# First-trip peeling of the loops that store the normalised transpose and compute the QKV projections

A Trainium2 kernel in raw Bass, reviewed for correctness before it was run.

## The reference

~~~python
import numpy as np
import jax
import jax.numpy as jnp
def _softmax(x, axis=-1):
    return jax.nn.softmax(x, axis=axis)
def _gelu(x):
    return jax.nn.gelu(x, approximate=True)
def _silu(x):
    return jax.nn.silu(x)
def _sigmoid(x):
    return jax.nn.sigmoid(x)
def _layernorm(x, axis=-1, eps=1e-05):
    m = jnp.mean(x, axis=axis, keepdims=True)
    v = jnp.var(x, axis=axis, keepdims=True)
    return (x - m) / jnp.sqrt(v + eps)
def _scatter_add(tgt, idx, src, axis=0):
    return tgt.at[idx].add(src)
def _segment_sum(src, seg, n):
    return jax.ops.segment_sum(src, seg, n)
kernel_name = 'mk_macaron_d1_jaxref_r8_10a83b'
def setup_inputs(seed: int=0):
    np.random.seed(seed)
    _w = jnp.asarray
    def _L0_attn_setup():
        import jax, jax.numpy as jnp
        import numpy as np
        D_MODEL = 128
        N_HEADS = 16
        HEAD_DIM = D_MODEL // N_HEADS
        MAX_LEN = 256
        BATCH = 2
        SEQ = 256
        key = jax.random.key(seed)
        ks = jax.random.split(key, 10)
        s = 1.0 / np.sqrt(D_MODEL)
        inp = {'x': jax.random.normal(ks[0], (BATCH, SEQ, D_MODEL), dtype=jnp.float32), 'Wq': jax.random.uniform(ks[1], (D_MODEL, D_MODEL), jnp.float32, -s, s), 'bq': jax.random.uniform(ks[2], (D_MODEL,), jnp.float32, -s, s), 'Wk': jax.random.uniform(ks[3], (D_MODEL, D_MODEL), jnp.float32, -s, s), 'bk': jax.random.uniform(ks[4], (D_MODEL,), jnp.float32, -s, s), 'Wv': jax.random.uniform(ks[5], (D_MODEL, D_MODEL), jnp.float32, -s, s), 'bv': jax.random.uniform(ks[6], (D_MODEL,), jnp.float32, -s, s), 'Wo': jax.random.uniform(ks[7], (D_MODEL, D_MODEL), jnp.float32, -s, s), 'bo': jax.random.uniform(ks[8], (D_MODEL,), jnp.float32, -s, s), 'rel_emb': jax.random.normal(ks[9], (MAX_LEN * 2 - 1, HEAD_DIM), dtype=jnp.float32)}
        return inp
    _L0_attn_in = _L0_attn_setup()
    def _L0_ffn_setup():
        import jax, jax.numpy as jnp
        import numpy as np
        LN_EPS = 1e-05
        def _swiglu(h, w_gate_up, w_down):
            gu = h @ w_gate_up.T
            gate, up = jnp.split(gu, 2, axis=-1)
            return jax.nn.silu(gate) * up @ w_down.T
        key = jax.random.key(seed)
        ks = jax.random.split(key, 6)
        d_model, d_ff, E = (128, 512, 8)
        shared_d_ff = d_ff // 4
        routed_d_ff = d_ff - shared_d_ff
        B, S = (4, 256)
        x = jax.random.normal(ks[0], (B, S, d_model), dtype=jnp.float32)
        ln_gamma = jnp.ones((d_model,), jnp.float32)
        ln_beta = jnp.zeros((d_model,), jnp.float32)
        router_w = jax.random.normal(ks[1], (E, d_model), jnp.float32) * 0.02
        gate_up_w = jax.random.normal(ks[2], (E, 2 * routed_d_ff, d_model), jnp.float32) * (1.0 / np.sqrt(d_model))
        down_w = jax.random.normal(ks[3], (E, d_model, routed_d_ff), jnp.float32) * (1.0 / np.sqrt(routed_d_ff))
        shared_gate_up_w = jax.random.normal(ks[4], (2 * shared_d_ff, d_model), jnp.float32) * (1.0 / np.sqrt(d_model))
        shared_down_w = jax.random.normal(ks[5], (d_model, shared_d_ff), jnp.float32) * (1.0 / np.sqrt(shared_d_ff))
        return dict(x=x, ln_gamma=ln_gamma, ln_beta=ln_beta, router_w=router_w, gate_up_w=gate_up_w, down_w=down_w, shared_gate_up_w=shared_gate_up_w, shared_down_w=shared_down_w)
    _L0_ffn_in = _L0_ffn_setup()
    _d = {'L0_attn_x': _L0_attn_in['x'], 'L0_attn_Wq': _L0_attn_in['Wq'], 'L0_attn_bq': _L0_attn_in['bq'], 'L0_attn_Wk': _L0_attn_in['Wk'], 'L0_attn_bk': _L0_attn_in['bk'], 'L0_attn_Wv': _L0_attn_in['Wv'], 'L0_attn_bv': _L0_attn_in['bv'], 'L0_attn_Wo': _L0_attn_in['Wo'], 'L0_attn_bo': _L0_attn_in['bo'], 'L0_attn_rel_emb': _L0_attn_in['rel_emb'], 'L0_ffn_ln_gamma': _L0_ffn_in['ln_gamma'], 'L0_ffn_ln_beta': _L0_ffn_in['ln_beta'], 'L0_ffn_router_w': _L0_ffn_in['router_w'], 'L0_ffn_gate_up_w': _L0_ffn_in['gate_up_w'], 'L0_ffn_down_w': _L0_ffn_in['down_w'], 'L0_ffn_shared_gate_up_w': _L0_ffn_in['shared_gate_up_w'], 'L0_ffn_shared_down_w': _L0_ffn_in['shared_down_w']}
    _x0 = _d['L0_attn_x']
    _d['L0_attn_x'] = jax.random.normal(jax.random.fold_in(jax.random.key(seed), 1), (16, 512, 128), dtype=_x0.dtype)
    del _x0
    return _d
def reference(L0_attn_x, L0_attn_Wq, L0_attn_bq, L0_attn_Wk, L0_attn_bk, L0_attn_Wv, L0_attn_bv, L0_attn_Wo, L0_attn_bo, L0_attn_rel_emb, L0_ffn_ln_gamma, L0_ffn_ln_beta, L0_ffn_router_w, L0_ffn_gate_up_w, L0_ffn_down_w, L0_ffn_shared_gate_up_w, L0_ffn_shared_down_w):
    def _L0_attn_ref(x, Wq, bq, Wk, bk, Wv, bv, Wo, bo, rel_emb):
        import jax, jax.numpy as jnp
        import numpy as np
        D_MODEL = 128
        N_HEADS = 16
        HEAD_DIM = D_MODEL // N_HEADS
        MAX_LEN = 256
        BATCH = 2
        SEQ = 256
        B, L, _ = x.shape
        def lin(x, W, b):
            return jnp.einsum('bld,ed->ble', x, W) + b
        def split_heads(t):
            return t.reshape(B, L, N_HEADS, HEAD_DIM).transpose(0, 2, 1, 3)
        q = split_heads(lin(x, Wq, bq))
        k = split_heads(lin(x, Wk, bk))
        v = split_heads(lin(x, Wv, bv))
        r = jnp.arange(L)
        idx = r[None, :] - r[:, None] + (MAX_LEN - 1)
        rel = rel_emb[idx]
        qk = jnp.einsum('bhld,bhrd->bhlr', q, k) / np.sqrt(HEAD_DIM)
        qk = qk + jnp.einsum('bhld,lrd->bhlr', q, rel)
        att = jax.nn.softmax(qk, axis=-1)
        out = jnp.einsum('bhlr,bhrd->bhld', att, v)
        out = out.transpose(0, 2, 1, 3).reshape(B, L, D_MODEL)
        return lin(out, Wo, bo)
    def _L0_ffn_ref(x, ln_gamma, ln_beta, router_w, gate_up_w, down_w, shared_gate_up_w, shared_down_w):
        import jax, jax.numpy as jnp
        import numpy as np
        LN_EPS = 1e-05
        def _swiglu(h, w_gate_up, w_down):
            gu = h @ w_gate_up.T
            gate, up = jnp.split(gu, 2, axis=-1)
            return jax.nn.silu(gate) * up @ w_down.T
        B, S, D = x.shape
        E = router_w.shape[0]
        top_k = 2
        xt = x.reshape(-1, D)
        mu = jnp.mean(xt, axis=-1, keepdims=True)
        var = jnp.mean(jnp.square(xt - mu), axis=-1, keepdims=True)
        normed = (xt - mu) * jax.lax.rsqrt(var + LN_EPS) * ln_gamma + ln_beta
        logits = normed.astype(jnp.float32) @ router_w.T
        probs = jax.nn.softmax(logits, axis=-1)
        top_v, top_i = jax.lax.top_k(probs, top_k)
        gates = jax.nn.softmax(top_v, axis=-1)
        comb = jnp.sum(jax.nn.one_hot(top_i, E, dtype=gates.dtype) * gates[..., None], axis=1)
        out = jnp.zeros_like(normed)
        for e in range(E):
            y = _swiglu(normed, gate_up_w[e], down_w[e])
            out = out + comb[:, e, None] * y
        out = out + _swiglu(normed, shared_gate_up_w, shared_down_w)
        return out.reshape(B, S, D)
    x = L0_attn_x
    x = x + 0.5 * _L0_ffn_ref(_layernorm(x, axis=-1), L0_ffn_ln_gamma, L0_ffn_ln_beta, L0_ffn_router_w, L0_ffn_gate_up_w, L0_ffn_down_w, L0_ffn_shared_gate_up_w, L0_ffn_shared_down_w)
    x = x + _L0_attn_ref(_layernorm(x, axis=-1), L0_attn_Wq, L0_attn_bq, L0_attn_Wk, L0_attn_bk, L0_attn_Wv, L0_attn_bv, L0_attn_Wo, L0_attn_bo, L0_attn_rel_emb)
    x = x + 0.5 * _L0_ffn_ref(_layernorm(x, axis=-1), L0_ffn_ln_gamma, L0_ffn_ln_beta, L0_ffn_router_w, L0_ffn_gate_up_w, L0_ffn_down_w, L0_ffn_shared_gate_up_w, L0_ffn_shared_down_w)
    return x
_drawn_inputs = setup_inputs
def setup_inputs(seed=0):
    import zlib
    import numpy as np
    out = dict(_drawn_inputs(seed))
    spreads = {'L0_ffn_ln_gamma': (1.0, 0.2), 'L0_ffn_ln_beta': (0.0, 0.1)}
    factors = {'L0_attn_bq': 3.994, 'L0_attn_bk': 8.0}
    for name, (base, spread) in spreads.items():
        noise = np.random.default_rng([zlib.crc32(name.encode()), seed]).standard_normal(out[name].shape)
        drawn = base * np.exp(spread * noise) if base else spread * noise
        out[name] = jnp.asarray(drawn.astype(out[name].dtype))
    for name, factor in factors.items():
        out[name] = (out[name] * factor).astype(out[name].dtype)
    return out
~~~

## The kernel before

This version passed the check below.

Parts that the change does not touch are left out, as marked.

~~~python
from contextlib import ExitStack
import numpy as np
import concourse.bass as bass
from concourse import mybir
F32 = mybir.dt.float32
F32R = mybir.dt.float32r
ALU = mybir.AluOpType
ACT = mybir.ActivationFunctionType
AX = mybir.AxisListType.X
P = 128
D = 128
B, L = 16, 512
TOK = B * L
NT = TOK // P
JT = L // P
E, FF, SFF = 8, 384, 128
FC = FF // P
H, HD = 16, 8
MAXLEN = 256
LN_EPS = 1e-5
A8 = 8
NQ = L // A8
GT = 16
NG = NQ // GT
RELW = L + NQ - 1
KEYS32 = L // 32
REC = 2 * L + 2 * L + L
def slot_free(i, n, k):
    return i * n + max(k - 1, 0)
def snapped(eng, *values):
    for v in values:
        if not isinstance(v, int):
            eng.compute_val(v)
    return values
class Sems:
    def __init__(self, nc, ctx, prefix):
        self.nc, self.ctx, self.prefix, self.made = nc, ctx, prefix, {}
    def __call__(self, name):
        if name not in self.made:
            self.made[name] = self.ctx.enter_context(self.nc.semaphore(f"{self.prefix}_{name}"))
        return self.made[name]
def build(nc, T):
    with ExitStack() as top:
        def sb(ctx, name, shape, dt=F32):
            return ctx.enter_context(nc.sbuf_tensor(name, shape, dt))
        def ps(ctx, name, shape):
            return ctx.enter_context(nc.psum_tensor(name, shape, F32))
        def dram(name, shape):
            return nc.dram_tensor(name, shape, F32).ap()
        XR = sb(top, "residual", [P, NT, D])
# ... lines 51 to 53 left out
        bet = sb(top, "beta_col", [P, 1])
        xn_t = dram("normed_T", [P, TOK])
        rec = dram("qkv_record", [B, P, REC])
        qd = dram("q_by_query", [B, 2, A8, P, NQ])
        rsd = dram("row_sums", [B * NG, P, GT])
        otd = dram("attn_out_T", [B, P, L])
        with nc.semaphore("load_in") as s_in, nc.semaphore("load_c") as s_c, nc.Block() as block:
# ... lines 61 to 75 left out
        def ln_phase(tag, XN, times):
            with ExitStack() as c:
                S = Sems(nc, c, tag)
# ... lines 79 to 86 left out
                def _(dve):
                    for k in range(times):
                        src = XR if k == 0 else XN
                        with dve.Fori(0, NT // 4) as i:
                            for j in range(4):
                                nc.vector.bn_stats(st[:, bass.ds(4 * i + j, 1), :].rearrange("p a b -> p (a b)"),
                                                   src[:, bass.ds(4 * i + j, 1), :].rearrange("p a b -> p (a b)")
                                                   ).then_inc(S(f"st{k}"), 1)
                        dve.wait_ge(S(f"st{k}"), NT)
                        for n in range(NT):
                            nc.vector.bn_aggr(mv[:, n, :], st[:, n, :]).then_inc(S(f"mv{k}"), 1)
                        dve.wait_ge(S(f"rs{k}"), 1)
                        with dve.Fori(0, NT // 4) as i:
                            for j in range(4):
                                t = 4 * i + j
                                nc.vector.tensor_scalar(XN[:, bass.ds(t, 1), :], src[:, bass.ds(t, 1), :],
                                                        mv[:, bass.ds(t, 1), 0], rs[:, bass.ds(t, 1)],
                                                        ALU.subtract, ALU.mult).then_inc(S(f"xn{k}"), 1)
                        dve.wait_ge(S(f"xn{k}"), NT)
                @block.gpsimd
                def _(pool):
                    for k in range(times):
                        pool.wait_ge(S(f"mv{k}"), NT)
                        nc.gpsimd.tensor_scalar(ve[:], mv[:, :, 1], LN_EPS, None, ALU.add).then_inc(S(f"ve{k}"), 1)
                        pool.wait_ge(S(f"ve{k}"), 1)
                        nc.gpsimd.tensor_tensor(rs[:], ve[:], mhalf[:], ALU.pow).then_inc(S(f"rs{k}"), 1)
        def ffn(tag, outer):
            with ExitStack() as c:
                comb = sb(c, tag + "_comb", [P, NT, E])
                with ExitStack() as c2:
                    XN = sb(c2, tag + "_XN", [P, NT, D])
                    ln_phase(tag + "ln", XN, 2)
                    LG = sb(c2, tag + "_logits", [P, NT, E])
                    rT = sb(c2, tag + "_routerT", [P, E])
                    w8 = sb(c2, tag + "_w8", [P, E])
                    nT = [sb(c2, f"{tag}_nT{q}", [P, L]) for q in range(2)]
                    XNs = [sb(c2, f"{tag}_XNs{q}", [P, JT, D]) for q in range(2)]
                    with ExitStack() as c3:
                        psT = [ps(c3, f"{tag}_psT{q}", [P, L]) for q in range(2)]
                        psL = [ps(c3, f"{tag}_psL{q}", [P, L]) for q in range(2)]
                        S = Sems(nc, c3, tag + "tr")
                        s_w, s_tp, s_nT, s_lg, s_lgc, s_st = (S(x) for x in ("w", "tp", "nT", "lg", "lgc", "st"))
                        block = c3.enter_context(nc.Block())
                        NB = NT // JT
                        @block.sync
                        def _(sp):
                            sp.dma_start(rT[:], T["routerT"]).then_inc(s_w, 16)
                            sp.dma_start(w8[:], T["w8"]).then_inc(s_w, 16)
                            with sp.Fori(0, NB // 2) as i2:
                                for q in range(2):
                                    done, stored = snapped(sp, i2 * 2 + q + 1, 16 * (i2 * 2 + q))
                                    sp.wait_ge(s_nT, done)
                                    sp.wait_ge(s_st, stored)
                                    sp.dma_start(xn_t[:, bass.ds((i2 * 2 + q) * L, L)], nT[q][:]).then_inc(s_st, 16)
                            sp.wait_ge(s_w, 32)
                            sp.wait_ge(s_st, 16 * NB)
                        @block.tensor
                        def _(pe):
                            pe.wait_ge(s_w, 32)
                            def block_(i, q, first):
                                if not first:
                                    pe.wait_ge(s_nT, i - 1)
                                for j in range(JT):
                                    m = nc.tensor.transpose(psT[q][:, j * P:(j + 1) * P], XNs[q][:, j, :], ident[:])
                                m.then_inc(s_tp, 1)
                                pe.wait_ge(s_nT, i + 1)
                                if not first:
                                    pe.wait_ge(s_lgc, i - 1)
                                for j in range(JT):
                                    m = nc.tensor.matmul(psL[q][:, j * E:(j + 1) * E], nT[q][:, j * P:(j + 1) * P],
                                                         rT[:], start=True, stop=True)
                                m.then_inc(s_lg, 1)
                            for q in range(2):
                                pe.wait_ge(S("xs"), q + 1)
                                block_(q, q, True)
                            with pe.Fori(1, NB // 2) as i2:
                                for q in range(2):
                                    pe.wait_ge(S("xs"), i2 * 2 + q + 1)
                                    block_(i2 * 2 + q, q, False)
                        @block.vector
                        def _(dve):
                            def stage(i, q, first):
                                if not first:
                                    dve.wait_ge(s_tp, i - 1)
                                nc.vector.tensor_copy(XNs[q][:], XN[:, bass.ds(i * JT, JT), :]).then_inc(S("xs"), 1)
                            for q in range(2):
                                stage(q, q, True)
                            with dve.Fori(1, NB // 2) as i2:
                                for q in range(2):
                                    stage(i2 * 2 + q, q, False)
                        @block.scalar
                        def _(act):
                            def evac(i, q, first):
                                act.wait_ge(s_tp, i + 1)
                                if not first:
                                    act.wait_ge(s_st, 16 * (i - 1))
                                    act.wait_ge(s_lg, i - 1)
                                nc.scalar.activation(nT[q][:], psT[q][:], ACT.Identity, bias=bet[:], scale=gam[:]
                                                     ).then_inc(s_nT, 1)
                                act.wait_ge(s_lg, i + 1)
                                nc.scalar.activation(LG[:, bass.ds(i * JT, JT), :],
                                                     psL[q][:, 0:JT * E].rearrange("p (j e) -> p j e", e=E),
                                                     ACT.Copy).then_inc(s_lgc, 1)
                            for q in range(2):
                                evac(q, q, True)
                            with act.Fori(1, NB // 2) as i2:
                                for q in range(2):
                                    evac(i2 * 2 + q, q, False)
                    with ExitStack() as c3:
                        S = Sems(nc, c3, tag + "rt")
# ... lines 197 to 244 left out
                with ExitStack() as c3:
                    NC_ = 1 + E * FC
# ... lines 247 to 249 left out
                    nin = sb(c3, tag + "_nin", [P, L])
                    nT = sb(c3, tag + "_nTe", [P, L])
                    sg = [sb(c3, f"{tag}_sg{q}", [P, L]) for q in range(2)]
                    h = [sb(c3, f"{tag}_h{q}", [P, L]) for q in range(2)]
# ... lines 254 to 257 left out
                    S = Sems(nc, c3, tag + "ex")
                    s_w, s_ld, s_nT, s_gu, s_sg, s_h, s_dn, s_ac, s_x = (
                        S(x) for x in ("w", "ld", "nT", "gu", "sg", "h", "dn", "ac", "x"))
                    block = c3.enter_context(nc.Block())
                    expert_of = [0] + [1 + k // FC for k in range(E * FC)]
                    last_of = [k == NC_ - 1 or expert_of[k + 1] != expert_of[k] for k in range(NC_)]
                    first_of = [k == 0 or expert_of[k - 1] != expert_of[k] for k in range(NC_)]
                    NE = 1 + E
                    @block.sync
                    def _(sp):
                        sp.dma_start(Wg[:], T["WgT"]).then_inc(s_w, 16)
                        sp.dma_start(Wu[:], T["WuT"]).then_inc(s_w, 16)
                        sp.dma_start(Wd[:], T["WdT"]).then_inc(s_w, 16)
                        sp.dma_start(nin[:], xn_t[:, 0:L]).then_inc(s_ld, 16)
                        with sp.Fori(1, B) as i:
                            sp.wait_ge(s_nT, i)
                            sp.dma_start(nin[:], xn_t[:, bass.ds(i * L, L)]).then_inc(s_ld, 16)
                    @block.scalar
                    def _(act):
                        def blk(i, first):
                            act.wait_ge(s_ld, 16 * i + 16)
                            if not first:
                                act.wait_ge(s_gu, i * NC_)
                            nc.scalar.activation(nT[:], nin[:], ACT.Copy).then_inc(s_nT, 1)
                            for k in range(NC_):
                                act.wait_ge(s_gu, i * NC_ + k + 1)
                                if k >= 2 or not first:
                                    act.wait_ge(s_h, slot_free(i, NC_, k))
                                q = k % 2
                                nc.scalar.activation(sg[q][:], psG[q][:], ACT.Silu).then_inc(s_sg, 1)
                        blk(0, True)
                        with act.Fori(1, B) as i:
                            blk(i, False)
                    @block.vector
                    def _(dve):
                        def blk(i, first):
                            for k in range(NC_):
                                q = k % 2
                                dve.wait_ge(s_sg, i * NC_ + k + 1)
                                if k >= 2 or not first:
                                    dve.wait_ge(s_dn, slot_free(i, NC_, k))
                                nc.vector.tensor_tensor(h[q][:], psU[q][:], sg[q][:], ALU.mult).then_inc(s_h, 1)
                                if k >= 1 and last_of[k - 1]:
                                    add(i, expert_of[k - 1], k - 1)
                            add(i, NE - 1, NC_ - 1)
                            dve.wait_ge(s_ac, (i + 1) * NE * JT)
                            x = XR[:, bass.ds(i * JT, JT), :]
                            nc.vector.scalar_tensor_tensor(out=x, in0=acc[:], scalar=0.5, in1=x,
                                                           op0=ALU.mult, op1=ALU.add).then_inc(s_x, 1)
                            dve.wait_ge(s_x, i + 1)
                        def add(i, e, k):
# ... lines 309 to 311 left out
                            for j in range(JT):
                                if e == 0:
                                    ins = nc.vector.tensor_copy(acc[:, j, :], psD[0][:, j, :])
                                else:
                                    ins = nc.vector.scalar_tensor_tensor(
                                        out=acc[:, j, :], in0=psD[e % 2][:, j, :],
                                        scalar=comb[:, bass.ds(i * JT + j, 1), e - 1], in1=acc[:, j, :],
                                        op0=ALU.mult, op1=ALU.add)
                                ins.then_inc(s_ac, 1)
                        blk(0, True)
                        with dve.Fori(1, B) as i:
                            blk(i, False)
                    @block.tensor
                    def _(pe):
                        pe.wait_ge(s_w, 48)
                        def blk(i, first):
                            pe.wait_ge(s_nT, i + 1)
                            def gate_up(k):
                                q = k % 2
                                if k >= 2 or not first:
                                    pe.wait_ge(s_h, slot_free(i, NC_, k))
                                nc.tensor.matmul(psG[q][:], Wg[:, k, :], nT[:], start=True, stop=True)
                                nc.tensor.matmul(psU[q][:], Wu[:, k, :], nT[:], start=True, stop=True).then_inc(s_gu, 1)
                            def down(k):
                                e = expert_of[k]
                                pe.wait_ge(s_h, i * NC_ + k + 1)
                                if first_of[k] and (e >= 2 or not first):
                                    pe.wait_ge(s_ac, slot_free(i, NE, e) * JT)
                                for j in range(JT):
                                    m = nc.tensor.matmul(psD[e % 2][:, j, :], h[k % 2][:, j * P:(j + 1) * P],
                                                         Wd[:, k, :], start=first_of[k] and j == 0, stop=last_of[k],
                                                         skip_group_check=True)
                                m.then_inc(s_dn, 1)
                            gate_up(0)
                            for k in range(NC_):
                                if k + 1 < NC_:
                                    gate_up(k + 1)
                                down(k)
                        blk(0, True)
                        with pe.Fori(1, B) as i:
                            blk(i, False)
        ffn("f1", top)
        attention(nc, T, top, sb, ps, XR, ident, rec, qd, rsd, otd, ln_phase)
        ffn("f2", top)
        with nc.semaphore("store_out") as s_out, nc.Block() as block:
            @block.sync
            def _(sp):
                ov = T["out"].rearrange("(n p) d -> p n d", p=P)
                for q in range(4):
                    sp.dma_start(ov[:, 16 * q:16 * q + 16, :], XR[:, 16 * q:16 * q + 16, :]).then_inc(s_out, 16)
                sp.wait_ge(s_out, 64)
def attention(nc, T, top, sb, ps, XR, ident, rec, qd, rsd, otd, ln_phase):
    tag = "at"
    with ExitStack() as c:
        XN = sb(c, "at_XN", [P, NT, D])
        ln_phase("atln", XN, 1)
        wq = sb(c, "at_WqT", [P, D])
        wk = sb(c, "at_WkT", [P, D])
        wv = sb(c, "at_WvT", [P, D])
        bq = sb(c, "at_bq", [P, 1])
        bk = sb(c, "at_bk", [P, 1])
        bks = sb(c, "at_bk_scaled", [P, 1])
        bv = sb(c, "at_bv", [P, 1])
        XNs = sb(c, "at_XNs", [P, JT, D])
        xT = sb(c, "at_xT", [P, L])
        Qf = sb(c, "at_Qf", [P, L])
        Kf = sb(c, "at_Kf", [P, L])
        Vf = sb(c, "at_Vf", [P, L])
        R = [sb(c, f"at_rec{q}", [P, REC], F32R) for q in range(2)]
        psT = ps(c, "at_psT", [P, L])
        psQ = [ps(c, f"at_psQ{q}", [P, L]) for q in range(3)]
        S = Sems(nc, c, "qkv")
        s_w, s_xs, s_tp, s_xT, s_mm, s_f, s_b, s_r, s_st = (
            S(x) for x in ("w", "xs", "tp", "xT", "mm", "f", "b", "r", "st"))
        isq = float(1.0 / np.sqrt(HD))
        block = c.enter_context(nc.Block())
        @block.sync
        def _(sp):
            for dst, src in ((wq, "WqT"), (wk, "WkT"), (wv, "WvT"), (bq, "bq"), (bk, "bk"), (bv, "bv")):
                sp.dma_start(dst[:], T[src]).then_inc(s_w, 16)
            sp.wait_ge(s_w, 96)
            with sp.Fori(0, B // 2) as b2:
                for q in range(2):
                    b = b2 * 2 + q
                    done, stored = snapped(sp, (b + 1) * 5, 48 * b)
                    sp.wait_ge(s_r, done)
                    sp.wait_ge(s_st, stored)
                    sp.dma_start(rec[bass.ds(b, 1), :, :].rearrange("a p n -> (a p) n"), R[q][:].bitcast(F32)
                                 ).then_inc(s_st, 16)
                    for part in range(2):
                        src = R[q][:, (2 + part) * L:(3 + part) * L].bitcast(F32).rearrange("p (a t) -> p a t", a=A8)
                        dst = qd[bass.ds(b, 1), part, :, :, :].rearrange("b a p t -> p (b a) t")
                        sp.dma_start(dst, src).then_inc(s_st, 16)
            sp.wait_ge(s_st, 48 * B)
        @block.tensor
        def _(pe):
            pe.wait_ge(s_w, 96)
            with pe.Fori(0, B) as b:
                pe.wait_ge(s_xs, b + 1)
                for j in range(JT):
                    m = nc.tensor.transpose(psT[:, j * P:(j + 1) * P], XNs[:, j, :], ident[:])
                m.then_inc(s_tp, 1)
                pe.wait_ge(s_xT, b + 1)
                for n, w in enumerate((wq, wk, wv)):
                    pe.wait_ge(s_f, b * 3)
                    nc.tensor.matmul(psQ[n][:], w[:], xT[:], start=True, stop=True).then_inc(s_mm, 1)
        @block.scalar
        def _(act):
            act.wait_ge(s_w, 96)
            nc.scalar.activation(bks[:], bk[:], ACT.Copy, scale=isq).then_inc(s_b, 1)
            act.wait_ge(s_b, 1)
            with act.Fori(0, B) as b:
                act.wait_ge(s_tp, b + 1)
                act.wait_ge(s_mm, b * 3)
                nc.scalar.activation(xT[:], psT[:], ACT.Copy).then_inc(s_xT, 1)
                act.wait_ge(s_r, b * 5)
                for n, (dst, bias, scale) in enumerate(((Qf, bq, 1.0), (Kf, bks, isq), (Vf, bv, 1.0))):
                    act.wait_ge(s_mm, b * 3 + n + 1)
                    nc.scalar.activation(dst[:], psQ[n][:], ACT.Identity, bias=bias[:], scale=scale).then_inc(s_f, 1)
        @block.vector
        def _(dve):
            def seq(b, q, first):
                if first:
                    if b >= 1:
                        dve.wait_ge(s_tp, b)
                else:
                    dve.wait_ge(s_tp, b)
                    dve.wait_ge(s_st, 48 * (b - 1))
                nc.vector.tensor_copy(XNs[:], XN[:, bass.ds(b * JT, JT), :]).then_inc(s_xs, 1)
                r = R[q]
                for n, (src, at) in enumerate(((Qf, 2), (Kf, 0))):
                    dve.wait_ge(s_f, b * 3 + n + 1)
                    nc.vector.tensor_copy(r[:, at * L:(at + 1) * L], src[:]).then_inc(s_r, 1)
                    dve.wait_ge(s_r, b * 5 + 2 * n + 1)
                    nc.vector.tensor_tensor(r[:, (at + 1) * L:(at + 2) * L], src[:],
                                            r[:, at * L:(at + 1) * L].bitcast(F32), ALU.subtract).then_inc(s_r, 1)
                dve.wait_ge(s_f, b * 3 + 3)
                nc.vector.transpose(r[:, 4 * L:5 * L].bitcast(F32), Vf[:]).then_inc(s_r, 1)
            for q in range(2):
                seq(q, q, True)
            with dve.Fori(1, B // 2) as b2:
                for q in range(2):
                    seq(b2 * 2 + q, q, False)
    with ExitStack() as c:
        RA = sb(c, "rel_hi", [P, RELW], F32R)
        RB = sb(c, "rel_lo", [P, RELW], F32R)
        RF = sb(c, "rel_f32", [P, RELW])
        maskh = sb(c, "mask_head", [P, H])
        maska = sb(c, "mask_a", [P, A8])
        KQ = sb(c, "record_ring", [P, 2, REC], F32R)
        M0 = sb(c, "q_by_query_ring", [P, 2, H, NQ])
        NS = 8
        SQ = [sb(c, f"stat_q{s}", [P, 2, H, A8], F32R) for s in range(NS)]
        SR = [sb(c, f"stat_r{s}", [P, H, A8], F32R) for s in range(NS)]
        nmx = sb(c, "neg_max", [P, 4])
        Pr = [sb(c, f"probs{s}", [P, L]) for s in range(4)]
        PT = [sb(c, f"probs_T{s}", [P, KEYS32, 4, GT, A8]) for s in range(2)]
        W = sb(c, "values_diag", [P, 4, KEYS32, 4, HD])
        rs = sb(c, "row_sum", [P, 2, GT])
        rb = sb(c, "row_sum_T", [P, 2, A8, GT])
        ri = sb(c, "recip_sum", [P, A8, GT])
        OT = sb(c, "attn_out", [P, A8, NQ])
        psS = [ps(c, f"ps_scores{s}", [P, L]) for s in range(4)]
        psO = [ps(c, f"ps_out{s}", [P, GT, A8]) for s in range(2)]
        S = Sems(nc, c, "att")
        (s_rf, s_rh, s_rec, s_m0, s_ex, s_sc, s_mx, s_p, s_tr, s_wz, s_we, s_pv, s_rs, s_rb, s_ri, s_o, s_ot, s_mk) = (
            S(x) for x in ("relf", "rel", "rec", "m0", "expanded", "scores", "max", "probs", "transposed", "wzero",
                           "wexp", "pv", "rsum_out", "rsum_in", "recip", "out", "out_st", "masks"))
        block = c.enter_context(nc.Block())
        @block.sync
        def _(sp):
            for part in range(2):
                for a in range(A8):
                    p0 = part * 64 + a * HD
                    off = L - 1 - (NQ - 1) - NQ * a
                    sp.dma_start(RF[p0:p0 + HD, :], T["relT"][:, off:off + RELW]).then_inc(s_rf, 16)
            sp.dma_start(maskh[:], T["maskh"]).then_inc(s_mk, 16)
            sp.dma_start(maska[:], T["maska"]).then_inc(s_mk, 16)
            def load(b, par):
                sp.dma_start(KQ[:, bass.ds(par, 1), :].rearrange("p o n -> p (o n)").bitcast(F32),
                             rec[bass.ds(b, 1), :, :].rearrange("a p n -> (a p) n")).then_inc(s_rec, 16)
                for part in range(2):
                    for a in range(A8):
                        p0 = part * 64 + a * HD
                        src = qd[bass.ds(b, 1), part, a, :, :].rearrange("b (h d) t -> d (b h) t", d=HD)
                        sp.dma_start(M0[p0:p0 + HD, bass.ds(par, 1), :, :].rearrange("p o h t -> p (o h) t"), src
                                     ).then_inc(s_m0, 16)
            def seq(b, first, last):
                ahead, n_rec, n_m0, n_o, n_sc, n_we = snapped(
                    sp, (b + 1) % 2, 16 * (b + 1), 256 * (b + 1), b * NG, b * NQ, 4 * b)
                sp.wait_ge(s_rec, n_rec)
                sp.wait_ge(s_m0, n_m0)
                for g in range(NG):
                    G = b * NG + g
                    n_p, n_rs, n_ri, n_rb = snapped(sp, (G + 1) * GT, 16 * (G + 1), G - 1, 64 * G)
                    sp.wait_ge(s_p, n_p)
                    sp.dma_start(rsd[bass.ds(G, 1), :, :].rearrange("o p t -> (o p) t"), rs[:, g % 2, :]
                                 ).then_inc(s_rs, 16)
                    sp.wait_ge(s_rs, n_rs)
                    if not (first and g < 2):
                        sp.wait_ge(s_ri, n_ri)
                    if not (first and g == 0):
                        sp.wait_ge(s_rb, n_rb)
                    for hh in range(4):
                        src = rsd[bass.ds(G, 1), :, :].rearrange("o (k hh a) t -> hh (o k) (a t)", k=4, hh=4)[hh]
                        src = src.unsqueeze(1).broadcast_to([4, HD, A8 * GT])
                        dst = rb[32 * hh:32 * hh + 32, g % 2, :, :].rearrange("p a t -> p (a t)")
                        sp.dma_start(dst, src).then_inc(s_rb, 16)
                    if g == 0 and not first:
                        sp.wait_ge(s_o, n_o)
                        sp.dma_start(otd[bass.ds(b - 1, 1), :, :].rearrange("a p n -> (a p) n"),
                                     OT[:].rearrange("p a t -> p (a t)")).then_inc(s_ot, 16)
                    if g == 1 and not last:
                        if not first:
                            sp.wait_ge(s_sc, n_sc)
                            sp.wait_ge(s_we, n_we)
                        load(b + 1, ahead)
            load(0, 0)
            seq(0, True, False)
            with sp.Fori(1, B - 1) as b:
                seq(b, False, False)
            seq(B - 1, False, True)
            sp.wait_ge(s_o, B * NG)
            sp.dma_start(otd[B - 1], OT[:].rearrange("p a t -> p (a t)")).then_inc(s_ot, 16)
            sp.wait_ge(s_ot, 16 * B)
        @block.gpsimd
        def _(pool):
            pool.wait_ge(s_mk, 32)
            mh = maskh[:].unsqueeze(2).broadcast_to([P, H, A8]).unsqueeze(1).broadcast_to([P, 2, H, A8])
            ma = maska[:].unsqueeze(1).broadcast_to([P, H, A8])
            def seq(b, first):
                pool.wait_ge(s_rec, 16 * (b + 1))
                pool.wait_ge(s_m0, 256 * (b + 1))
                par = b % 2
                for t in range(NQ):
                    n = b * NQ + t
                    s = t % NS
                    if not (first and t < NS):
                        pool.wait_ge(s_sc, n - NS + 1)
                    q = KQ[:, bass.ds(par, 1), 2 * L:4 * L].bitcast(F32).rearrange(
                        "p o (c a t) -> p (o c) a t", c=2, a=A8)[:, :, :, t]
                    q = q.unsqueeze(2).broadcast_to([P, 2, H, A8])
                    nc.gpsimd.tensor_tensor(SQ[s][:], q, mh, ALU.mult).then_inc(s_ex, 1)
                    m0 = M0[:, bass.ds(par, 1), :, t].rearrange("p o h -> p (o h)")
                    nc.gpsimd.tensor_tensor(SR[s][:], m0.unsqueeze(2).broadcast_to([P, H, A8]), ma, ALU.mult
                                            ).then_inc(s_ex, 1)
            seq(0, True)
            with pool.Fori(1, B) as b:
                seq(b, False)
        @block.tensor
        def _(pe):
            pe.wait_ge(s_rh, 2)
            def values(G, par, first2):
                pe.wait_ge(s_tr, (G + 1) * GT)
                if not first2:
                    pe.wait_ge(s_o, G - 1)
                for r in range(KEYS32):
# ... lines 569 to 573 left out
                m.then_inc(s_pv, 1)
            def seq(b, first):
                pe.wait_ge(s_rec, 16 * (b + 1))
                par = b % 2
                for t in range(NQ):
                    n = b * NQ + t
                    s, bank = t % NS, t % 4
                    pe.wait_ge(s_ex, 2 * (n + 1))
                    if not (first and t < 4):
                        pe.wait_ge(s_p, n - 3)
                    khi = KQ[:, bass.ds(par, 1), 0:L].rearrange("p o n -> p (o n)")
                    klo = KQ[:, bass.ds(par, 1), L:2 * L].rearrange("p o n -> p (o n)")
                    qh = SQ[s][:, 0, :, :].rearrange("p h a -> p (h a)")
                    ql = SQ[s][:, 1, :, :].rearrange("p h a -> p (h a)")
                    qr = SR[s][:].rearrange("p h a -> p (h a)")
                    w0 = NQ - 1 - t
                    nc.tensor.matmul(psS[bank][:], qr, RA[:, w0:w0 + L], start=True, stop=False)
                    nc.tensor.matmul(psS[bank][:], qr, RB[:, w0:w0 + L], start=False, stop=False)
                    nc.tensor.matmul(psS[bank][:], qh, khi, start=False, stop=False)
                    nc.tensor.matmul(psS[bank][:], qh, klo, start=False, stop=False)
                    nc.tensor.matmul(psS[bank][:], ql, khi, start=False, stop=True).then_inc(s_sc, 1)
                    if t % GT == 3 and not (first and t == 3):
                        g = t // GT
                        if g == 1:
                            pe.wait_ge(s_we, 4 * (b + 1))
                        values(b * NG + g - 1, (g - 1) % 2, first and g < 3)
            seq(0, True)
            with pe.Fori(1, B) as b:
                seq(b, False)
            values(B * NG - 1, 1, False)
        @block.vector
        def _(dve):
# ... lines 606 to 610 left out
            def transpose(b, t, first):
                dve.wait_ge(s_p, b * NQ + t + 1)
                g, tt = t // GT, t % GT
                if tt == 0 and not (first and g < 2):
                    dve.wait_ge(s_pv, b * NG + g - 1)
                nc.vector.transpose(PT[g % 2][:, :, :, tt, :],
                                    Pr[t % 4][:].rearrange("p (r x) -> p r x", x=32)).then_inc(s_tr, 1)
            def norm(G, g, first2, b):
# ... lines 619 to 626 left out
                nc.vector.tensor_tensor(OT[:, :, g * GT:(g + 1) * GT].rearrange("p a t -> p t a"), psO[g % 2][:],
                                        ri[:].rearrange("p a t -> p t a"), ALU.mult).then_inc(s_o, 1)
            def seq(b, first):
                for t in range(NQ):
                    n = b * NQ + t
                    dve.wait_ge(s_sc, n + 1)
                    if not (first and t < 4):
                        dve.wait_ge(s_p, n - 3)
                    nc.vector.reduce_max(nmx[:, t % 4:t % 4 + 1], psS[t % 4][:], AX, negate=True).then_inc(s_mx, 1)
                    if t >= 1:
                        transpose(b, t - 1, first)
# ... lines 638 to 651 left out
        def _(act):
            def seq(b, first):
                for t in range(NQ):
                    n = b * NQ + t
# ... lines 656 to 663 left out
                    if t == 10:
# ... lines 665 to 669 left out
                        for k in range(4):
                            p = slice(32 * k, 32 * k + 32)
                            src = KQ[p, bass.ds(b % 2, 1), 4 * L:5 * L].bitcast(F32).rearrange(
                                "p o (r hh d) -> p (o hh) r d", hh=4, d=HD)
                            nc.scalar.activation(W[p, :, :, k, :], src, ACT.Copy).then_inc(s_we, 1)
            seq(0, True)
            with act.Fori(1, B) as b:
                seq(b, False)
    with ExitStack() as c:
# ... lines 679 to 683 left out
        S = Sems(nc, c, "oproj")
# ... lines 685 to 687 left out
        def _(sp):
            sp.dma_start(wo[:], T["WoT"]).then_inc(s_w, 16)
            sp.dma_start(bo[:], T["bo"].broadcast_to([P, D])).then_inc(s_w, 16)
            def load(b, q):
                sp.dma_start(Os[q][:], otd[bass.ds(b, 1), :, :].rearrange("a p n -> (a p) n")).then_inc(s_ld, 16)
            for q in range(2):
                if q:
                    sp.wait_ge(s_ld, 16)
                load(q, q)
            with sp.Fori(1, B // 2) as b2:
                for q in range(2):
                    b = b2 * 2 + q
                    used, loaded = snapped(sp, b - 1, 16 * b)
                    sp.wait_ge(s_mm, used)
                    sp.wait_ge(s_ld, loaded)
                    load(b, q)
        @block.tensor
        def _(pe):
            pe.wait_ge(s_w, 32)
            def seq(b, q, first):
                pe.wait_ge(s_ld, 16 * (b + 1))
                if not first:
                    pe.wait_ge(s_y, b - 1)
                for j in range(JT):
                    m = nc.tensor.matmul(psE[q][:, j, :], Os[q][:, j * P:(j + 1) * P], wo[:], start=True, stop=True)
                m.then_inc(s_mm, 1)
            for q in range(2):
                seq(q, q, True)
# ... lines 716 to 719 left out
        def _(dve):
            dve.wait_ge(s_w, 32)
            with dve.Fori(0, B // 2) as b2:
                for q in range(2):
                    b = b2 * 2 + q
                    dve.wait_ge(s_mm, b + 1)
                    nc.vector.tensor_tensor(yo[:], psE[q][:], bo[:].unsqueeze(1).broadcast_to([P, JT, D]), ALU.add
                                            ).then_inc(s_y, 1)
# ... lines 728 to 731 left out
_F = np.float32
def kernel(**inputs):
# ... lines 734 to 763 left out
    T = {k[3:]: nc.dram_tensor(k, v.shape, F32, kind="ExternalInput").ap() for k, v in arrays.items()}
    T["out"] = nc.dram_tensor("out", (TOK, D), F32, kind="ExternalOutput").ap()
# ... lines 766 to 769 left out
~~~

## The change

The change peels the first trip out of the loops in the router-transpose store and in the QKV stage of attention, so that waits whose threshold would be zero on that trip are no longer issued. The loop bodies become `store(...)` and `seq(b, first)` helpers, called once or twice with Python integers and then from a `Fori` that starts at 1. On the tensor engine the wait on `s_f` is also hoisted out of the three-projection loop, because its threshold does not depend on `n`. Data flow and arithmetic are meant to stay as they were.

~~~diff
--- before.py
+++ after.py
@@ -131,14 +131,19 @@
                         @block.sync
                         def _(sp):
                             sp.dma_start(rT[:], T["routerT"]).then_inc(s_w, 16)
                             sp.dma_start(w8[:], T["w8"]).then_inc(s_w, 16)
-                            with sp.Fori(0, NB // 2) as i2:
+                            def store(i, q):
+                                done, stored = snapped(sp, i + 1, 16 * i)
+                                sp.wait_ge(s_nT, done)
+                                if not (isinstance(i, int) and i == 0):
+                                    sp.wait_ge(s_st, stored)
+                                sp.dma_start(xn_t[:, bass.ds(i * L, L)], nT[q][:]).then_inc(s_st, 16)
+                            for q in range(2):
+                                store(q, q)
+                            with sp.Fori(1, NB // 2) as i2:
                                 for q in range(2):
-                                    done, stored = snapped(sp, i2 * 2 + q + 1, 16 * (i2 * 2 + q))
-                                    sp.wait_ge(s_nT, done)
-                                    sp.wait_ge(s_st, stored)
-                                    sp.dma_start(xn_t[:, bass.ds((i2 * 2 + q) * L, L)], nT[q][:]).then_inc(s_st, 16)
+                                    store(i2 * 2 + q, q)
                             sp.wait_ge(s_w, 32)
                             sp.wait_ge(s_st, 16 * NB)
                         @block.tensor
                         def _(pe):
@@ -389,46 +394,59 @@
         def _(sp):
             for dst, src in ((wq, "WqT"), (wk, "WkT"), (wv, "WvT"), (bq, "bq"), (bk, "bk"), (bv, "bv")):
                 sp.dma_start(dst[:], T[src]).then_inc(s_w, 16)
             sp.wait_ge(s_w, 96)
-            with sp.Fori(0, B // 2) as b2:
+            def store(b, q, first):
+                done, stored = snapped(sp, (b + 1) * 5, 48 * b)
+                sp.wait_ge(s_r, done)
+                if not first:
+                    sp.wait_ge(s_st, stored)
+                sp.dma_start(rec[bass.ds(b, 1), :, :].rearrange("a p n -> (a p) n"), R[q][:].bitcast(F32)
+                             ).then_inc(s_st, 16)
+                for part in range(2):
+                    src = R[q][:, (2 + part) * L:(3 + part) * L].bitcast(F32).rearrange("p (a t) -> p a t", a=A8)
+                    dst = qd[bass.ds(b, 1), part, :, :, :].rearrange("b a p t -> p (b a) t")
+                    sp.dma_start(dst, src).then_inc(s_st, 16)
+            store(0, 0, True)
+            store(1, 1, False)
+            with sp.Fori(1, B // 2) as b2:
                 for q in range(2):
-                    b = b2 * 2 + q
-                    done, stored = snapped(sp, (b + 1) * 5, 48 * b)
-                    sp.wait_ge(s_r, done)
-                    sp.wait_ge(s_st, stored)
-                    sp.dma_start(rec[bass.ds(b, 1), :, :].rearrange("a p n -> (a p) n"), R[q][:].bitcast(F32)
-                                 ).then_inc(s_st, 16)
-                    for part in range(2):
-                        src = R[q][:, (2 + part) * L:(3 + part) * L].bitcast(F32).rearrange("p (a t) -> p a t", a=A8)
-                        dst = qd[bass.ds(b, 1), part, :, :, :].rearrange("b a p t -> p (b a) t")
-                        sp.dma_start(dst, src).then_inc(s_st, 16)
+                    store(b2 * 2 + q, q, False)
             sp.wait_ge(s_st, 48 * B)
         @block.tensor
         def _(pe):
             pe.wait_ge(s_w, 96)
-            with pe.Fori(0, B) as b:
+            def seq(b, first):
                 pe.wait_ge(s_xs, b + 1)
                 for j in range(JT):
                     m = nc.tensor.transpose(psT[:, j * P:(j + 1) * P], XNs[:, j, :], ident[:])
                 m.then_inc(s_tp, 1)
                 pe.wait_ge(s_xT, b + 1)
+                if not first:
+                    pe.wait_ge(s_f, b * 3)
                 for n, w in enumerate((wq, wk, wv)):
-                    pe.wait_ge(s_f, b * 3)
                     nc.tensor.matmul(psQ[n][:], w[:], xT[:], start=True, stop=True).then_inc(s_mm, 1)
+            seq(0, True)
+            with pe.Fori(1, B) as b:
+                seq(b, False)
         @block.scalar
         def _(act):
             act.wait_ge(s_w, 96)
             nc.scalar.activation(bks[:], bk[:], ACT.Copy, scale=isq).then_inc(s_b, 1)
             act.wait_ge(s_b, 1)
-            with act.Fori(0, B) as b:
+            def seq(b, first):
                 act.wait_ge(s_tp, b + 1)
-                act.wait_ge(s_mm, b * 3)
+                if not first:
+                    act.wait_ge(s_mm, b * 3)
                 nc.scalar.activation(xT[:], psT[:], ACT.Copy).then_inc(s_xT, 1)
-                act.wait_ge(s_r, b * 5)
+                if not first:
+                    act.wait_ge(s_r, b * 5)
                 for n, (dst, bias, scale) in enumerate(((Qf, bq, 1.0), (Kf, bks, isq), (Vf, bv, 1.0))):
                     act.wait_ge(s_mm, b * 3 + n + 1)
                     nc.scalar.activation(dst[:], psQ[n][:], ACT.Identity, bias=bias[:], scale=scale).then_inc(s_f, 1)
+            seq(0, True)
+            with act.Fori(1, B) as b:
+                seq(b, False)
         @block.vector
         def _(dve):
             def seq(b, q, first):
                 if first:
~~~

## The check

The check is the build for the chip, then a run in the instruction-level simulator with its race detector on. The run must end, and the outputs must be finite and agree with the reference within bounds. The ways it can end:

A. it passes
B. a data race: two accesses to the same memory (SBUF, PSUM or DRAM) that nothing orders, a PSUM bank conflict among them
C. a semaphore race: a wait that different increments can meet, or an increment or clear that is not ordered with a wait and can change what the wait sees
D. deadlock or hang: instructions wait on each other for ever, whether the build finds the cycle, the simulator stops, or the run times out
E. NaN or inf turns up in an output or on the way
F. wrong values: finite, but they differ from the reference by more than the check allows
G. a read of memory that was never written or still holds another tile's data, or an access out of bounds
H. the build refuses the kernel: no space, an operand or instruction that the hardware rules do not allow, or a check of the builder such as low-precision accumulation
I. the chip stops the program with an error

## The review, before the run

**Trip counts.** In the FFN store, `NB = 64 // 4 = 16`. `store(0,0)` and `store(1,1)` cover blocks 0 and 1, and `sp.Fori(1, NB // 2)` covers 2 to 15. That is 16 DMAs, and the tail `sp.wait_ge(s_st, 16 * NB)` asks for 256 = 16·16. In attention, `store(0, 0, True)`, `store(1, 1, False)` and `Fori(1, 8)` cover 16 sequences of three DMAs: 768 = `48 * B`. PE and ACT run `seq(0, True)` plus `Fori(1, 16)`, again 16 trips, matching DVE's 2 + 14.

**Dropped waits.** Each skipped wait had threshold zero at index 0: `s_st` at `16*0` and `48*0`, `s_f` at `0*3`, `s_mm` at `0*3`, `s_r` at `0*5`. Block 1 still waits: FFN `store(1,1)` waits for `s_st` 16, attention `store(1,1,False)` for 48.

**DMA semaphore `s_st` (attention).** Three DMAs share it in flight, so a threshold must not be met by a mixture of stores. Store b is issued only after `s_st >= 48*b`. DVE's `dve.wait_ge(s_st, 48 * (b - 1))` can therefore be met only by stores 0 to b-2, which are exactly the ones that cover the earlier use of `R[q]`. With b=2 it waits for 48; store 1 is not issued before 48 is reached. In the FFN, ACT waits for `16 * (i - 1)`, and store i-1 is issued only after that same value.

**`xT` and `psT`.** ACT overwrites `xT` on trip b after `s_mm >= 3b`, so on trip 1 it waits for all three matmuls of trip 0. PE rewrites `psT` on trip 1 after its own trip-0 `pe.wait_ge(s_xT, b + 1)`, hence after ACT has read it.

**`psQ` banks.** The hoisted `pe.wait_ge(s_f, b * 3)` precedes all three matmuls with the same threshold the loop repeated. On trip 1 it is 3, so all three evacuations of trip 0 are complete. On trip 0 there is no earlier evacuation in this block, and every matmul has `start=True`.

**`Qf`, `Kf`, `Vf`.** ACT rewrites them on trip b after `s_r >= 5b`. DVE increments `s_r` five times per sequence, the fifth at the `Vf` transpose. Trip 1 waits for 5.

**`XNs`.** DVE is unchanged: b=1 waits for `s_tp` 1, later trips for `s_tp` b.

**Deadlock trace of trip 0.** DVE gives `s_xs`=1, PE gives `s_tp`=1, ACT gives `s_xT`=1, PE gives `s_mm`=1..3, ACT gives `s_f`=1..3, DVE gives `s_r`=5, SP stores. Trip 1 then needs `s_tp`=1, `s_xs`=2, `s_f`=3, `s_mm`=3 and `s_r`=5, all already produced or reachable. No wait that guards an overwrite points at its own trip's consumer.

**Build with integer indices.** `snapped` skips ints. `bass.ds(int, 1)` on `rec` and `qd`, with a rearrange that merges a size-1 axis, already occurs in the attention `load(0, 0)`. `bass.ds(0, L)` has the same form as the integer call in `blk(0, True)`. `Fori(1, ...)` on SP, ACT and PE already exists elsewhere. Engine registers in the loops hold the same expressions as before.

**Name capture.** FFN `store` uses `nT[q]`, and `nT` is rebound later in `ffn`. The helper is called only inside its own block's body, as the old code was.

**Uninitialised reads and numerics.** First reads of `nT[q]` and `R[q]` by SP stay behind `s_nT >= i+1` and `s_r >= 5(b+1)`. No arithmetic, dtype or layout changed.

**Least trusted place.** The peeled attention stores deserve the least trust, since three DMAs share `s_st` with a DVE wait and their addresses are now static for b=0 and 1. The counts above and the existing static `load(0, 0)` close it.

Chances: A 95%, B 1%, C 1%, D 1%, E 0%, F 0.5%, G 0.5%, H 1%, I 0%.

Forecast: A

## The result

The version passed the check.

## Which parts matter

Each of these was run through the same check:

- the change without its part at lines 135 to 140 (from `with sp.Fori(0, NB // 2) as i2:`) of the kernel before: passed the check
- the change without its part at lines 393 to 404 (from `with sp.Fori(0, B // 2) as b2:`) of the kernel before: passed the check

## Why

It passes because every wait that went away either had a threshold of zero or repeated, on the same engine, the `s_f` wait already issued in that trip for the same value, and every other wait is still issued at the same place relative to the work it guards. The kernel before, with the zero waits, passed; so did the changed version. The two partial runs agree: restoring the old FFN store loop alone passed, and so did restoring the old attention store loop alone. Neither store peel is needed for the other parts to hold.

**The stores and `s_st`.** This is the riskiest place, because several DMAs raise one semaphore. Attention issues three DMAs of 16 per sequence. `store(0, 0, True)` skips a wait for 0, while `store(1, 1, False)` still waits for 48. DVE at b = 2 rewrites `R[0]` after `dve.wait_ge(s_st, 48 * (b - 1))`, which is 48. Since store 1 is not issued before 48 is reached, only the three DMAs of store 0 can supply that 48.

The small slip would have been to treat both peeled stores as first. Stores 0 and 1 could then be in flight together, and 48 could be met by a mixture, for example 40 from one and 8 from the other. `R[0]` could then be overwritten while store 0 still reads it (not run).

The FFN store has the same edge. Its guard, `if not (isinstance(i, int) and i == 0):`, skips only block 0. Without `and i == 0`, the wait for 16 at block 1 would vanish, and ACT's `act.wait_ge(s_st, 16 * (i - 1))` at i = 2 would have the same two sources (not run).

**Counts.** The FFN store makes 2 + 7·2 = 16 DMAs, against a tail wait of 256. Attention makes 2 + 14 = 16 stores, against 768. PE and ACT make 1 + 15 = 16 trips. A store loop left at 0 beside the peeled calls would have stored two blocks twice and put the count of `s_st` ahead of every later threshold (not run).

**`psQ` and the hoisted wait.** `pe.wait_ge(s_f, b * 3)` does not depend on `n`, so one issue before the three matmuls orders what three issues did. On trip 1 it asks for 3, which is all three evacuations of trip 0.

**`xT`, `Qf`, `Kf`, `Vf`.** These have one copy each, and only one trip is peeled. Trip 1 keeps `s_mm` 3 and `s_r` 5; DVE raises `s_r` five times per sequence.

**What is not settled.** The PE and ACT peels were not run without each other or without the hoist, so their safety rests on the whole version's pass and on the counts. Some of their remaining waits may be implied by in-order work on the other engines; no run shows that.

## On a chip

No chip run is shown. The Trainium skill's page on DMA states that two DMAs in flight on one semaphore can satisfy a wait before the earlier one has landed, and the code closes this by issuing each store only after the previous total is reached. Real DMA timing and the value of each semaphore at kernel start rest on nothing shown.

## The review in hindsight

The forecast of A was right. The deciding step was checking that each skipped wait had threshold zero and that "Block 1 still waits: FFN `store(1,1)` waits for `s_st` 16, attention `store(1,1,False)` for 48." The second deciding step was asking whether DVE's 48 at b = 2 could be met by anything but store 0, and closing it with "store 1 is not issued before 48 is reached."

The review also named the attention stores as the least trusted place. The run without that part passed as well, so the other parts did not need that peel to pass the check. The trip counts and the claim that the hoisted `s_f` wait has the same threshold hold when counted again. No real flaw appears in the argument.

## What to carry to other kernels

When a first trip is peeled to drop waits, compute each dropped threshold at that trip's index: a wait for zero orders nothing, and a positive one may go only where something else, such as an earlier wait on the same engine, already gives the same order. Where two buffers are peeled together, check the second peeled call separately, because its threshold may already be positive. For a semaphore shared by several DMAs, confirm that no later DMA is issued before the total that another engine waits for is reached, because the Trainium skill's page on DMA states that a later DMA's early completions can fill the count. Then recount peeled calls plus loop trips against the tail wait.
